# A change to a kernel

A Trainium2 kernel in Tile for eight cores. Each change is traced through the code before it is run; then its result is given, and at the end why.

## The kernel

This version passes the check below. Lines that stand in the diff are not repeated here, as marked.

~~~python
import contextlib
import numpy as np
import ml_dtypes
# ... lines 4 to 12 stand in the diff
    P = 128
    ident = np.eye(P, dtype=np.float32)
    swap = np.zeros((P, P), np.float32)
    for c in range(P):
        swap[c, c ^ 1] = 1.0
    c = np.arange(P)
    m = (c % 8) // 2
    freq = np.exp((2 * m).astype(np.float32) * np.float32(-np.log(10000.0) / 8))
    col = np.arange(512)
    tok = 2 * (col % 256) + col // 256
    ang = tok.astype(np.float32)[None, :] * freq[:, None].astype(np.float32)
    cos = np.cos(ang)
    sin = np.sin(ang) * np.where(c % 2 == 0, -1.0, 1.0)[:, None]
    mask = np.stack([((c % 64) // 8 == i).astype(np.float32) for i in range(8)], 1)
    cws = np.zeros((P, 8, 128), np.float32)
    for e in range(8):
# ... lines 29 to 35 stand in the diff
        o += v.shape[1]
    return np.concatenate(list(parts.values()), 1).astype(ml_dtypes.bfloat16), off
def kernel(tc, ins, outs):
    nc = tc.nc
    V, S, G, T = nc.vector, nc.scalar, nc.gpsimd, nc.tensor
    out = outs[0]
    x = ins["L0_attn_x"]
    cdata, coff = _consts()
    cdram = nc.inline_tensor(cdata, name="kconsts")
    es = contextlib.ExitStack()
    cp = es.enter_context(tc.sbuf_pool(name="cp", bufs=1))
    wp = es.enter_context(tc.sbuf_pool(name="wp", bufs=2))
    pS = es.enter_context(tc.psum_pool(name="pS", bufs=2))
    pU = es.enter_context(tc.psum_pool(name="pU", bufs=1))
    pM = es.enter_context(tc.psum_pool(name="pM", bufs=3))
    def bc(ap, n):
        return ap.unsqueeze(len(ap.shape)).broadcast_to(list(ap.shape) + [n])
    xt = cp.tile([128, 2, 2, 2, 128], BF, name="xt")
    xv = x[:, :, :].rearrange("b (h p t) c -> b h p t c", h=2, t=2)
    K = cp.tile([128, cdata.shape[1]], BF, name="K")
    n1, n2 = coff["cos"][0], coff["cws"][0]
    wq = cp.tile([128, 3, 128], BF, name="wq")
    bq = cp.tile([128, 3], BF, name="bq")
    wl = cp.tile([128, 3], BF, name="wl")
    bl = cp.tile([1, 128], BF, name="bl")
# ... lines 61 to 67 stand in the diff
    nc.sync.dma_start(out=bl[:], in_=ins["L0_attn_b_lepe"][:].rearrange("(o c) -> o c", o=1))
    for h in range(2):
        nc.sync.dma_start(out=xt[:, 1, h], in_=xv[1, h])
    wn = cp.tile([128, 9, 2, 2, 128], BF, name="wn")
    bn = cp.tile([128, 9, 2, 2], BF, name="bn")
    for k, nm in enumerate(("w1", "w3")):
        nc.sync.dma_start(out=wn[:, 0:8, k, :, :],
                          in_=ins["L0_ffn_" + nm][:, :, :].rearrange("e (f s) d -> f e s d", s=2))
        nc.sync.dma_start(out=wn[:, 8, k, :, :],
                          in_=ins["L0_ffn_s" + nm][:, :].rearrange("(f s) d -> f s d", s=2))
    for k, nm in enumerate(("b1", "b3")):
        nc.sync.dma_start(out=bn[:, 0:8, k, :], in_=ins["L0_ffn_" + nm][:, :].rearrange("e (f s) -> f e s", s=2))
        nc.sync.dma_start(out=bn[:, 8, k, :], in_=ins["L0_ffn_s" + nm][:].rearrange("(f s) -> f s", s=2))
    w2n = cp.tile([128, 9, 128], BF, name="w2n")
    nc.sync.dma_start(out=w2n[:, 0:8, :], in_=ins["L0_ffn_w2"][:, :, :].rearrange("e d f -> d e f"))
    nc.sync.dma_start(out=w2n[:, 8, :], in_=ins["L0_ffn_sw2"][:, :])
    nc.sync.dma_start(out=K[:, n2:], in_=cdram[:, n2:])
    gwn = cp.tile([8, 128], BF, name="gwn")
    nc.sync.dma_start(out=gwn[:], in_=ins["L0_ffn_gate_w"][:, :])
    gb = cp.tile([128, 8], BF, name="gb")
    nc.sync.dma_start(out=gb[:], in_=ins["L0_ffn_gate_b"][:].partition_broadcast(128))
    b2a = cp.tile([9, 128], BF, name="b2a")
    nc.sync.dma_start(out=b2a[0:8, :], in_=ins["L0_ffn_b2"][:, :])
    nc.sync.dma_start(out=b2a[8:9, :], in_=ins["L0_ffn_sb2"][:].rearrange("(o f) -> o f", o=1))
    def C(k, lo=0, hi=None):
        o, n = coff[k]
        return K[:, o + lo:o + (n if hi is None else hi)]
    epsc = cp.tile([128, 1], F32, name="epsc")
# ... lines 96 to 101 stand in the diff
    V.memset(xn[:, :, :, :, 127:128], 1.0)
    xnT = cp.tile([128, 2, 2, 258], BF, name="xnT")
    V.memset(xnT[:, :, :, 0:1], 0.0)
    V.memset(xnT[:, :, :, 257:258], 0.0)
    Va = cp.tile([128, 2, 4, 16, 9], BF, name="Va")
    V.memset(Va[:, :, :, :, 8:9], 1.0)
    xTs = [cp.tile([128, 2, 128], BF, name="xTs%d" % i) for i in range(2)]
    for i in range(2):
        V.memset(xTs[i][96:128], 1.0)
    def rstd_pool(st, n):
        r = wp.tile([128, n], F32, name="rp%d" % n)
        G.tensor_scalar(out=r[:], in0=st[:, :, 1], scalar1=1e-5, scalar2=1.0, op0=OP.add, op1=OP.mult)
        G.tensor_tensor(out=r[:], in0=r[:], in1=mh[:, :n], op=OP.pow)
        return r
    def rstd_act(st, n):
        r = wp.tile([128, n], F32, name="ra%d" % n)
        S.activation(r[:], st[:, :, 1], A.Sqrt, bias=epsc[:])
        V.reciprocal(out=r[:], in_=r[:])
        return r
    WQ = cp.tile([128, 6, 128], BF, name="WQ")
    wqp = cp.tile([128, 3, 128], BF, name="wqp")
# ... lines 123 to 128 stand in the diff
        G.tensor_copy(out=wqp[:, 2, 127:128], in_=bq[:, 2:3])
        p = pM.tile([128, 3, 128], BF, name="pmt", tag="pm")
# ... lines 131 to 137 stand in the diff
            G.tensor_scalar(out=dg[:, t, :], in0=C("ident"), scalar1=w3[:, t:t + 1], scalar2=1.0, op0=OP.mult,
                            op1=OP.mult)
        p = pM.tile([128, 3, 128], F32, name="pm", tag="pm")
        for t in range(3):
            T.matmul(p[:, t, :], lhsT=wqp[:, 2, :], rhs=dg[:, t, :], start=True, stop=(t != 1))
            if t == 1:
                T.matmul(p[:, t, :], lhsT=C("e127")[0:1, :], rhs=bl[:], start=False, stop=True)
        V.tensor_copy(out=WQ[:, 3:6, :], in_=p[:])
# ... lines 146 to 159 stand in the diff
        yield
        p = pM.tile([128, 2, 128], BF, name="pmt", tag="pm")
        for t in range(2):
            T.transpose(out=p[:, t, :], in_=xn[:, b, h, t, :], identity=C("ident"))
        V.tensor_copy(out=xnT[:, b, :, 1 + 128 * h:129 + 128 * h], in_=p[:])
        yield
        rhs = xnT[:, b, :, 1 + 128 * h:129 + 128 * h]
        cs, sn = (C(k).rearrange("p (t q) -> p t q", t=2)[:, :, sl] for k in ("cos", "sin"))
        f = {}
        for s in (1, 0):
            p = pM.tile([128, 2, 128], F32, name="pm", tag="pm")
# ... lines 171 to 234 stand in the diff
    gT = cp.tile([128, 8], BF, name="gT")
    wnp = cp.tile([128, 9, 4, 128], BF, name="wnp")
    def ffn_weights():
        for e in range(9):
            w = wn[:, e].rearrange("p k s d -> p (k s) d")
            G.tensor_tensor(out=wnp[:, e, :, 0:127], in0=w[:, :, 0:127], in1=bc(w[:, :, 127], 127), op=OP.subtract)
            G.tensor_copy(out=wnp[:, e, :, 127], in_=bn[:, e].rearrange("p k s -> p (k s)"))
            p = pM.tile([128, 4, 128], BF, name="pmt", tag="pm")
            for q in range(4):
                T.transpose(out=p[:, q, :], in_=wnp[:, e, q, :], identity=C("ident"))
            V.tensor_copy(out=WF[:, e], in_=p[:])
            yield
        for lo, hi in ((0, 5), (5, 9)):
            p = pM.tile([128, 5, 128], BF, name="pmt", tag="pm")
            for e in range(lo, hi):
                T.transpose(out=p[:, e - lo, :], in_=w2n[:, e, :], identity=C("ident"))
            V.tensor_copy(out=W2[:, lo:hi, :], in_=p[:, :hi - lo, :])
            yield
        p = pM.tile([128, 8], BF, name="pmt", tag="pm")
        T.transpose(out=p[:], in_=gwn[:], identity=C("ident")[0:8, 0:8])
# ... lines 255 to 406 stand in the diff
            if not da:
                da = next(a, "end") == "end"
# ... lines 409 to 422 stand in the diff
~~~

## The check

Each version is built for the chip and then run in the instruction-level simulator with its race detector on. The run must end, and the outputs must be finite and agree with the reference within bounds. A version can fail by a data race, a semaphore race, a deadlock, NaN or inf, wrong values, a read of memory that it has not written, or a refusal by the build. The simulator fills memory that was never written with NaN and refuses most reads of bytes that still belong to an earlier tile. Tile gives a tile its slot at its first write; tiles of one tag take their slots in the order in which the code first writes them, while other ready work may be reordered; a deadlock over slots is found when the kernel is built.

## Change 1, to the kernel above

~~~diff
--- before.py
+++ after.py
@@ -4,9 +4,12 @@
 from concourse import mybir
 BF = mybir.dt.bfloat16
 F32 = mybir.dt.float32
+I32 = mybir.dt.int32
 A = mybir.ActivationFunctionType
 OP = mybir.AluOpType
 AX = mybir.AxisListType
+SCALE = float(1.0 / np.sqrt(8.0))
+SAFE_BOUND = 64.0 / SCALE
 def input_shard_spec():
     return {"L0_attn_x": (("core_a", "core_b", "hbm"), None, None)}
 def _consts():
@@ -29,7 +32,8 @@
         cws[e, e, :] = 1.0
     e127 = np.zeros((P, 128), np.float32)
     e127[0, 127] = 1.0
-    parts = dict(ident=ident, swap=swap, mask=mask, e127=e127, cos=cos, sin=sin, cws=cws.reshape(P, 1024))
+    hblk = (c[:, None] // 8 == c[None, :] // 8).astype(np.float32)
+    parts = dict(ident=ident, swap=swap, mask=mask, e127=e127, hblk=hblk, cos=cos, sin=sin, cws=cws.reshape(P, 1024))
     off, o = {}, 0
     for k, v in parts.items():
         off[k] = (o, v.shape[1])
@@ -61,7 +65,7 @@
     nc.sync.dma_start(out=xt[:, 0, 0], in_=xv[0, 0])
     nc.scalar.dma_start(out=wq[:], in_=ins["L0_attn_w_qkv"][:, :].rearrange("(s p) c -> p s c", p=128))
     nc.sync.dma_start(out=xt[:, 0, 1], in_=xv[0, 1])
-    nc.gpsimd.dma_start(out=bq[:], in_=ins["L0_attn_b_qkv"][:].rearrange("(s p) -> p s", p=128))
+    nc.scalar.dma_start(out=bq[:], in_=ins["L0_attn_b_qkv"][:].rearrange("(s p) -> p s", p=128))
     nc.sync.dma_start(out=K[:, :n1], in_=cdram[:, :n1])
     nc.sync.dma_start(out=K[:, n1:n2], in_=cdram[:, n1:n2])
     nc.sync.dma_start(out=wl[:], in_=ins["L0_attn_w_lepe"][:, :, :].rearrange("c o k -> c (o k)"))
@@ -96,6 +100,12 @@
     neg1 = cp.tile([128, 1], F32, name="neg1")
     V.memset(epsc[:], 1e-5)
     V.memset(neg1[:], -1.0)
+    ones = cp.tile([128, 256], BF, name="ones")
+    V.memset(ones[:], 1.0)
+    UP, PO = {}, {}
+    chunks = [(0, 0, (0, 1)), (0, 1, (0, 1)), (1, 0, (0, 1)), (1, 1, (0, 1))]
+    NACT = (0, 2, 4, 6, 8)
+    WARM = 20
     mh = cp.tile([128, 8], F32, name="mh")
     V.memset(mh[:], -0.5)
     xn = cp.tile([128, 2, 2, 2, 128], BF, name="xn")
@@ -123,6 +133,9 @@
     msk = cp.tile([128, 8], F32, name="msk")
     w3 = cp.tile([128, 6], F32, name="w3")
     dg = cp.tile([128, 3, 128], BF, name="dg")
+    safe = cp.tile([128, 1], F32, name="safe")
+    unsafe = cp.tile([1, 1], I32, name="unsafe")
+    a1s = cp.tile([128, 4, 2, 128], BF, name="a1s")
     def attn_weights():
         G.tensor_tensor(out=wqp[:, :, 0:127], in0=wq[:, :, 0:127], in1=bc(wq[:, :, 127], 127), op=OP.subtract)
         G.tensor_scalar(out=wqp[:, 0:2, 127], in0=bq[:, 0:2], scalar1=1.0, scalar2=1.0, op0=OP.add, op1=OP.mult)
@@ -131,7 +144,27 @@
         for s in range(3):
             T.transpose(out=p[:, s, :], in_=wqp[:, s, :], identity=C("ident"))
         S.activation(WQ[:, 0:3, :], p[:], A.Copy)
-        G.tensor_copy(out=msk[:], in_=C("mask"))
+    def bound_scores():
+        ssq = cp.tile([128, 2], F32, name="ssq")
+        junk = cp.tile([128, 128], BF, name="junk")
+        for s in range(2):
+            S.activation(junk[:], wq[:, s, :], A.Square, accum_out=ssq[:, s:s + 1])
+        bsq = cp.tile([128, 2], F32, name="bsq")
+        G.tensor_tensor(out=bsq[:], in0=bq[:, 0:2], in1=bq[:, 0:2], op=OP.mult)
+        ssb = cp.tile([128, 2], BF, name="ssb")
+        G.tensor_tensor(out=ssb[:], in0=bsq[:], in1=ssq[:], op=OP.add)
+        p = pM.tile([128, 2], F32, name="pm", tag="pm")
+        T.matmul(p[:], lhsT=C("hblk"), rhs=ssb[:], start=True, stop=True)
+        S.activation(ssq[:], p[:], A.Sqrt, scale=130.5)
+        G.tensor_scalar(out=ssq[:], in0=ssq[:], scalar1=2.85, scalar2=1.0, op0=OP.add, op1=OP.mult)
+        G.tensor_tensor(out=ssq[:, 0:1], in0=ssq[:, 0:1], in1=ssq[:, 1:2], op=OP.mult)
+        bad = cp.tile([128, 1], BF, name="bad")
+        G.tensor_scalar(out=bad[:], in0=ssq[:, 0:1], scalar1=SAFE_BOUND, scalar2=1.0, op0=OP.is_gt, op1=OP.mult)
+        p = pM.tile([128, 1], F32, name="pm", tag="pm")
+        T.matmul(p[:], lhsT=ones[:, 0:128], rhs=bad[:], start=True, stop=True)
+        V.tensor_scalar(out=safe[:], in0=p[:], scalar1=0.5, scalar2=None, op0=OP.is_lt)
+        V.tensor_scalar(out=unsafe[:], in0=p[0:1, :], scalar1=0.5, scalar2=None, op0=OP.is_gt)
+        G.tensor_scalar(out=msk[:], in0=C("mask"), scalar1=safe[:, 0:1], scalar2=1.0, op0=OP.mult, op1=OP.mult)
     def lepe_weights():
         G.tensor_copy(out=w3[:, 0:3], in_=wl[:])
         for t in range(3):
@@ -146,14 +179,14 @@
         yield
     Qr = cp.tile([128, 2, 2, 256], BF, name="Qr")
     Km = cp.tile([128, 2, 8, 2, 256], BF, name="Km")
-    def front(b, h, use_act):
+    def front(b, h, mode, Qd=None, Kd=None, Vd=None):
         sl = slice(128 * h, 128 * h + 128)
         st6 = wp.tile([128, 2, 6], F32, name="st6")
         st = wp.tile([128, 2, 2], F32, name="st")
         for t in range(2):
             V.bn_stats(out=st6[:, t, :], in_=xt[:, b, h, t, :])
             V.bn_aggr(out=st[:, t, :], in_=st6[:, t, :])
-        r = rstd_act(st, 2) if use_act else rstd_pool(st, 2)
+        r = rstd_act(st, 2) if mode == "first" else rstd_pool(st, 2)
         for t in range(2):
             V.tensor_scalar(out=xn[:, b, h, t, 0:127], in0=xt[:, b, h, t, 0:127], scalar1=st[:, t, 0:1],
                             scalar2=r[:, t:t + 1], op0=OP.subtract, op1=OP.mult)
@@ -171,64 +204,116 @@
             T.matmul(p[:], lhsT=WQ[:, s, :], rhs=rhs, start=True, stop=True)
             ex = wp.tile([128, 2, 128], BF, name="ex")
             S.activation(ex[:], p[:], A.Exp, bias=neg1[:])
-            f[s] = wp.tile([128, 2, 128], BF, name="f")
+            f[s] = wp.tile([128, 2, 128], BF, name="fr%d" % s)
             V.scalar_tensor_tensor(out=f[s][:], in0=ex[:], scalar=1.0, in1=p[:], op0=OP.min, op1=OP.max)
-        yield
+            yield
         for s in (1, 0):
             p2 = pM.tile([128, 2, 128], F32, name="pm", tag="pm")
             T.matmul(p2[:], lhsT=C("swap"), rhs=f[s][:], start=True, stop=True)
-            f1 = wp.tile([128, 2, 128], BF, name="f1")
+            f1 = wp.tile([128, 2, 128], BF, name="f1", bufs=4)
             V.tensor_tensor(out=f1[:], in0=f[s][:], in1=cs, op=OP.mult)
-            f2 = wp.tile([128, 2, 128], BF, name="f2")
+            f2 = wp.tile([128, 2, 128], BF, name="f2", bufs=4)
             V.tensor_tensor(out=f2[:], in0=p2[:], in1=sn, op=OP.mult)
-            if s == 1:
+            if s == 0:
+                V.tensor_tensor(out=Qr[:, b, :, sl] if Qd is None else Qd[:, b, :, sl], in0=f1[:], in1=f2[:],
+                                op=OP.add)
+            elif Kd is not None:
+                V.tensor_tensor(out=Kd[:, b, :, sl], in0=f1[:], in1=f2[:], op=OP.add)
+            else:
                 kr = wp.tile([128, 2, 128], BF, name="kr")
                 V.tensor_tensor(out=kr[:], in0=f1[:], in1=f2[:], op=OP.add)
                 for i in range(8):
-                    if i < 2:
-                        V.tensor_scalar(out=Km[:, b, i, :, sl], in0=kr[:], scalar1=msk[:, i:i + 1], scalar2=None,
-                                        op0=OP.mult)
+                    o = Km[:, b, i, :, sl]
+                    if i < 4:
+                        V.tensor_scalar(out=o, in0=kr[:], scalar1=msk[:, i:i + 1], scalar2=None, op0=OP.mult)
+                    elif mode == "first" and i >= 6:
+                        S.activation(o, kr[:], A.Copy, scale=msk[:, i:i + 1])
                     else:
-                        G.tensor_scalar(out=Km[:, b, i, :, sl], in0=kr[:], scalar1=msk[:, i:i + 1], scalar2=1.0,
-                                        op0=OP.mult, op1=OP.mult)
-            else:
-                V.tensor_tensor(out=Qr[:, b, :, sl], in0=f1[:], in1=f2[:], op=OP.add)
+                        G.tensor_scalar(out=o, in0=kr[:], scalar1=msk[:, i:i + 1], scalar2=1.0, op0=OP.mult,
+                                        op1=OP.mult)
             yield
         p = pM.tile([128, 2, 128], F32, name="pm", tag="pm")
         for t in range(2):
             T.matmul(p[:, t, :], lhsT=xnT[:, b, t, 1 + 128 * h:129 + 128 * h], rhs=WQ[:, 2, :], start=True, stop=True)
-        V.tensor_copy(out=Va[:, b, 2 * h:2 * h + 2, :, 0:8], in_=p[:].rearrange("p t (n d) -> p t n d", d=8))
-        yield
-    UP = {}
-    def attention(b, h):
+        pv = p[:].rearrange("p t (n d) -> p t n d", d=8)
+        if Vd is None:
+            V.tensor_scalar(out=Va[:, b, 2 * h:2 * h + 2, :, 0:8], in0=pv, scalar1=safe[:, 0:1], scalar2=None,
+                            op0=OP.mult)
+        else:
+            V.tensor_copy(out=Vd[:, b, 2 * h:2 * h + 2, :, :], in_=pv)
+        yield
+    def guarded_attention():
+        Q2 = cp.tile([128, 2, 2, 256], BF, name="Q2")
+        K2 = cp.tile([128, 2, 2, 256], BF, name="K2")
+        V2 = cp.tile([128, 2, 4, 16, 8], BF, name="V2")
+        for b in range(2):
+            for h in range(2):
+                drain(front(b, h, "slow", Q2, K2, V2))
+        mk = wp.tile([128, 8], F32, name="mk", bufs=1)
+        V.tensor_copy(out=mk[:], in_=C("mask"))
+        for b in range(2):
+            for i in range(8):
+                km = wp.tile([128, 2, 256], BF, name="km")
+                V.tensor_scalar(out=km[:], in0=K2[:, b], scalar1=mk[:, i:i + 1], scalar2=None, op0=OP.mult)
+                for tt in range(2):
+                    rows = slice(64 * tt, 64 * tt + 64)
+                    hd = 8 * tt + i
+                    for ch in range(4):
+                        h, t = ch // 2, ch % 2
+                        s = pM.tile([128, 512], F32, name="pm", tag="pm")
+                        T.matmul(s[:], lhsT=Q2[rows, b, t, 128 * h:128 * h + 128],
+                                 rhs=km[rows].rearrange("p t q -> p (t q)"), start=True, stop=True,
+                                 tile_position=(64 * tt, 0))
+                        nm = wp.tile([128, 2], F32, name="nm")
+                        V.tensor_reduce(out=nm[:, 0:1], in_=s[:], axis=AX.X, op=OP.max)
+                        V.tensor_scalar(out=nm[:, 0:1], in0=nm[:, 0:1], scalar1=-SCALE, scalar2=None, op0=OP.mult)
+                        e = wp.tile([128, 512], BF, name="es")
+                        S.activation(e[:], s[:], A.Exp, scale=SCALE, bias=nm[:, 0:1], accum_out=nm[:, 1:2])
+                        V.reciprocal(out=nm[:, 1:2], in_=nm[:, 1:2])
+                        pt = pM.tile([128, 4, 128], BF, name="pmt", tag="pm")
+                        for j in range(4):
+                            T.transpose(out=pt[:, j, :], in_=e[:, 128 * j:128 * j + 128], identity=C("ident"))
+                        eT = wp.tile([128, 4, 128], BF, name="eT")
+                        V.tensor_copy(out=eT[:], in_=pt[:])
+                        u = pM.tile([128, 8], F32, name="pm", tag="pm")
+                        for j in range(4):
+                            T.matmul(u[:], lhsT=eT[:, j, :], rhs=V2[:, b, 2 * (j % 2) + j // 2, hd, :],
+                                     start=(j == 0), stop=(j == 3))
+                        V.tensor_scalar(out=a1s[:, 2 * b + h, t, 8 * hd:8 * hd + 8], in0=u[:], scalar1=nm[:, 1:2],
+                                        scalar2=None, op0=OP.mult)
+    def attention(cid):
+        b, h, ts = chunks[cid]
+        nt = len(ts)
+        gn = 4 // nt
         sl = slice(128 * h, 128 * h + 128)
         U = pU.tile([128, 2, 16, 9], F32, name="U")
-        for ii in range(4):
+        n, total = 0, 16 * nt * 4
+        for ii in range(8 // gn):
             for kt in range(4):
                 kh, ktt = kt // 2, kt % 2
-                s = pS.tile([128, 2, 2, 2, 128], F32, name="s")
-                for gp in range(2):
+                s = pS.tile([128, 2, gn, nt, 128], F32, name="s")
+                for g in range(gn):
                     for tt in range(2):
                         rows = slice(64 * tt, 64 * tt + 64)
-                        T.matmul(s[:, tt, gp], lhsT=Km[rows, b, 2 * ii + gp, ktt, 128 * kh:128 * kh + 128],
-                                 rhs=Qr[rows, b, :, sl], start=True, stop=True, tile_position=(64 * tt, 0))
-                e = wp.tile([128, 2, 2, 2, 128], BF, name="e", bufs=3)
-                S.activation(e[:], s[:], A.Exp, scale=float(1.0 / np.sqrt(8.0)))
+                        T.matmul(s[:, tt, g], lhsT=Km[rows, b, gn * ii + g, ktt, 128 * kh:128 * kh + 128],
+                                 rhs=Qr[rows, b, ts[0]:ts[0] + nt, sl], start=True, stop=True,
+                                 tile_position=(64 * tt, 0))
+                e = wp.tile([128, 2, gn, nt, 128], BF, name="e", bufs=4)
+                S.activation(e[:], s[:], A.Exp, scale=SCALE)
                 for tt in range(2):
-                    for gp in range(2):
-                        hd = 8 * tt + 2 * ii + gp
-                        for t in range(2):
-                            first = (ii, kt, tt, gp, t) == (0, 0, 0, 0, 0)
-                            last = (ii, kt, tt, gp, t) == (3, 3, 1, 1, 1)
-                            T.matmul(U[:, t, hd, :], lhsT=e[:, tt, gp, t, :], rhs=Va[:, b, kt, hd, :],
-                                     start=first, stop=last)
+                    for g in range(gn):
+                        hd = 8 * tt + gn * ii + g
+                        for t in range(nt):
+                            T.matmul(U[:, t, hd, :], lhsT=e[:, tt, g, t, :], rhs=Va[:, b, kt, hd, :],
+                                     start=(n == 0), stop=(n == total - 1))
+                            n += 1
                 yield
-        rd = wp.tile([128, 2, 16], F32, name="rd")
-        V.reciprocal(out=rd[:], in_=U[:, :, :, 8])
-        a1 = wp.tile([128, 2, 128], F32, name="a1")
-        V.tensor_tensor(out=a1[:].rearrange("p t (n d) -> p t n d", d=8), in0=U[:, :, :, 0:8], in1=bc(rd[:], 8),
+        rd = wp.tile([128, nt, 16], F32, name="rd")
+        V.reciprocal(out=rd[:], in_=U[:, 0:nt, :, 8])
+        a1 = wp.tile([128, nt, 128], F32, name="a1")
+        V.tensor_tensor(out=a1[:].rearrange("p t (n d) -> p t n d", d=8), in0=U[:, 0:nt, :, 0:8], in1=bc(rd[:], 8),
                         op=OP.mult)
-        UP[b, h] = a1
+        UP[cid] = a1
         yield
     WF = cp.tile([128, 9, 4, 128], BF, name="WF")
     W2 = cp.tile([128, 9, 128], BF, name="W2")
@@ -255,152 +340,184 @@
         V.tensor_copy(out=gT[:], in_=p[:])
         yield
     mine = cp.tile([128, 4, 2, 128], BF, name="mine")
-    def post(b, h, tail):
-        ci = 2 * b + h
-        a1 = UP[b, h]
-        p = pM.tile([128, 2, 128], F32, name="pm", tag="pm")
-        for t in range(2):
+    def post(cid):
+        b, h, ts = chunks[cid]
+        nt = len(ts)
+        a1 = UP[cid]
+        p = pM.tile([128, nt, 128], F32, name="pm", tag="pm")
+        for j, t in enumerate(ts):
             o = 1 + 128 * h
             prv = xnT[:, b, 1, o - 1:o + 127] if t == 0 else xnT[:, b, 0, o:o + 128]
             nxt = xnT[:, b, 1, o:o + 128] if t == 0 else xnT[:, b, 0, o + 1:o + 129]
             for tap, l in enumerate((prv, xnT[:, b, t, o:o + 128], nxt)):
-                T.matmul(p[:, t, :], lhsT=l, rhs=WQ[:, 3 + tap, :], start=(tap == 0), stop=(tap == 2))
+                T.matmul(p[:, j, :], lhsT=l, rhs=WQ[:, 3 + tap, :], start=(tap == 0), stop=False)
+            T.matmul(p[:, j, :], lhsT=C("ident"), rhs=a1s[:, 2 * b + h, t, :], start=False, stop=True)
         V.tensor_tensor(out=a1[:], in0=a1[:], in1=p[:], op=OP.add)
-        st6 = wp.tile([128, 2, 6], F32, name="st6b")
-        st = wp.tile([128, 2, 2], F32, name="stb")
-        for t in range(2):
+        yield
+        st6 = wp.tile([128, nt, 6], F32, name="st6b")
+        st = wp.tile([128, nt, 2], F32, name="stb")
+        for t in range(nt):
             V.bn_stats(out=st6[:, t, :], in_=a1[:, t, :])
             V.bn_aggr(out=st[:, t, :], in_=st6[:, t, :])
-        r = rstd_pool(st, 2)
-        yield
-        x2 = wp.tile([128, 2, 128], F32, name="x2")
-        for t in range(2):
+        r = rstd_pool(st, nt)
+        yield
+        x2 = wp.tile([128, nt, 128], F32, name="x2")
+        for t in range(nt):
             V.tensor_scalar(out=a1[:, t, :], in0=a1[:, t, :], scalar1=st[:, t, 0:1], scalar2=r[:, t:t + 1],
                             op0=OP.subtract, op1=OP.mult)
-        V.tensor_tensor(out=x2[:], in0=a1[:], in1=xt[:, b, h], op=OP.add)
-        st6 = wp.tile([128, 2, 6], F32, name="st6b")
-        st = wp.tile([128, 2, 2], F32, name="stb")
-        for t in range(2):
+        V.tensor_tensor(out=x2[:], in0=a1[:], in1=xt[:, b, h, ts[0]:ts[0] + nt], op=OP.add)
+        yield
+        st6 = wp.tile([128, nt, 6], F32, name="st6b")
+        st = wp.tile([128, nt, 2], F32, name="stb")
+        for t in range(nt):
             V.bn_stats(out=st6[:, t, :], in_=x2[:, t, :])
             V.bn_aggr(out=st[:, t, :], in_=st6[:, t, :])
-        r = rstd_pool(st, 2)
-        yield
-        x2n = wp.tile([128, 2, 128], BF, name="x2n")
-        for t in range(2):
+        r = rstd_pool(st, nt)
+        yield
+        x2n = wp.tile([128, nt, 128], BF, name="x2n")
+        for t in range(nt):
             V.tensor_scalar(out=x2n[:, t, :], in0=x2[:, t, :], scalar1=st[:, t, 0:1], scalar2=r[:, t:t + 1],
                             op0=OP.subtract, op1=OP.mult)
-        p = pM.tile([128, 2, 128], BF, name="pmt", tag="pm")
-        for t in range(2):
+        p = pM.tile([128, nt, 128], BF, name="pmt", tag="pm")
+        for t in range(nt):
             T.transpose(out=p[:, t, :], in_=x2n[:, t, :], identity=C("ident"))
-        xB = xTs[ci % 2]
-        V.tensor_copy(out=xB[0:127], in_=p[0:127])
-        xT = wp.tile([128, 2, 128], BF, name="xT")
+        xB = xTs[cid % 2]
+        V.tensor_copy(out=xB[0:127, 0:nt], in_=p[0:127])
+        xT = wp.tile([128, nt, 128], BF, name="xT")
         V.tensor_copy(out=xT[:], in_=p[:])
         yield
-        p = pM.tile([128, 2, 8], F32, name="pm", tag="pm")
-        for t in range(2):
+        p = pM.tile([128, nt, 8], F32, name="pm", tag="pm")
+        for t in range(nt):
             T.matmul(p[:, t, :], lhsT=xT[:, t, :], rhs=gT[:], start=True, stop=True)
-        mx = wp.tile([128, 2], F32, name="mx")
+        mx = wp.tile([128, nt], F32, name="mx")
         V.tensor_reduce(out=mx[:], in_=p[:], axis=AX.X, op=OP.max)
-        lg = wp.tile([128, 2, 8], F32, name="lg")
+        lg = wp.tile([128, nt, 8], F32, name="lg")
         V.tensor_tensor(out=lg[:], in0=p[:], in1=bc(mx[:], 8), op=OP.subtract)
         S.activation(lg[:], lg[:], A.Exp)
-        sm = wp.tile([128, 2], F32, name="sm")
+        yield
+        sm = wp.tile([128, nt], F32, name="sm")
         V.tensor_reduce(out=sm[:], in_=lg[:], axis=AX.X, op=OP.add)
         V.reciprocal(out=sm[:], in_=sm[:])
         V.tensor_tensor(out=lg[:], in0=lg[:], in1=bc(sm[:], 8), op=OP.mult)
-        bi = wp.tile([128, 2, 8], F32, name="bi")
-        V.tensor_tensor(out=bi[:], in0=lg[:], in1=gb[:].unsqueeze(1).broadcast_to([128, 2, 8]), op=OP.add)
-        tp = wp.tile([128, 2, 8], F32, name="tp")
-        for t in range(2):
+        bi = wp.tile([128, nt, 8], F32, name="bi")
+        V.tensor_tensor(out=bi[:], in0=lg[:], in1=gb[:].unsqueeze(1).broadcast_to([128, nt, 8]), op=OP.add)
+        tp = wp.tile([128, nt, 8], F32, name="tp")
+        for t in range(nt):
             V.max(out=tp[:, t, :], in_=bi[:, t, :])
         V.tensor_tensor(out=bi[:], in0=bi[:], in1=bc(tp[:, :, 1], 8), op=OP.is_ge)
-        cw = wp.tile([128, 2, 9], BF, name="cw")
+        cw = wp.tile([128, nt, 9], BF, name="cw")
         V.memset(cw[:, :, 8:9], 1.0)
         V.tensor_tensor(out=cw[:, :, 0:8], in0=lg[:], in1=bi[:], op=OP.mult)
-        p = pM.tile([9, 2, 128], BF, name="pmt", tag="pm")
-        for t in range(2):
+        yield
+        p = pM.tile([9, nt, 128], BF, name="pmt", tag="pm")
+        for t in range(nt):
             T.transpose(out=p[:, t, :], in_=cw[:, t, :], identity=C("ident"))
-        cwT = wp.tile([9, 256], BF, name="cwT")
+        cwT = wp.tile([9, nt * 128], BF, name="cwT")
         V.tensor_copy(out=cwT[:], in_=p[:].rearrange("p a b -> p (a b)"))
-        yield
-        act = wp.tile([128, 9, 256], BF, name="act")
-        for pr in (4, 0, 1, 2, 3):
-            es_ = (2 * pr, 2 * pr + 1) if pr < 4 else (8,)
-            n = len(es_)
-            hp = wp.tile([128, 2, 2, 256], BF, name="hp")
-            for k, e in enumerate(es_):
-                h1 = pM.tile([128, 2, 256], F32, name="pm", tag="pm")
-                for s in range(2):
-                    T.matmul(h1[:, s, :], lhsT=WF[:, e, s, :], rhs=xB[:], start=True, stop=True)
-                h3 = pM.tile([128, 2, 256], F32, name="pm", tag="pm")
-                for s in range(2):
-                    T.matmul(h3[:, s, :], lhsT=WF[:, e, 2 + s, :], rhs=xB[:], start=True, stop=True)
-                h1c = wp.tile([128, 2, 256], BF, name="h1c")
-                if tail or e % 2 == 0:
+        PO[cid] = (x2, xB, cwT)
+        yield
+    def ffn(cid, nact):
+        b, h, ts = chunks[cid]
+        nt = len(ts)
+        x2, xB, cwT = PO[cid]
+        n = 128 * nt
+        un = 2 // nt
+        act = wp.tile([128, 9, n], BF, name="act")
+        units = [(8,)] + [tuple(range(un * u, un * u + un)) for u in range(8 // un)]
+        groups = [units[0:1]] + [units[1 + 2 * g:3 + 2 * g] for g in range(len(units) // 2)]
+        un_i = 0
+        for gi, grp in enumerate(groups):
+            el = [e for u in grp for e in u]
+            ne = len(el)
+            hp = wp.tile([128, 2, 4 // nt, n], BF, name="hp")
+            k = 0
+            for u in grp:
+                m = len(u)
+                h1 = pM.tile([128, 2, m, n], F32, name="pm", tag="pm")
+                for j, e in enumerate(u):
+                    for s in range(2):
+                        T.matmul(h1[:, s, j, :], lhsT=WF[:, e, s, :], rhs=xB[:, 0:nt], start=True, stop=True)
+                h3 = pM.tile([128, 2, m, n], F32, name="pm", tag="pm")
+                for j, e in enumerate(u):
+                    for s in range(2):
+                        T.matmul(h3[:, s, j, :], lhsT=WF[:, e, 2 + s, :], rhs=xB[:, 0:nt], start=True, stop=True)
+                h1c = wp.tile([128, 2, m, n], BF, name="h1c")
+                if un_i % 9 in nact:
                     S.activation(h1c[:], h1[:], A.Copy)
                 else:
                     V.tensor_copy(out=h1c[:], in_=h1[:])
-                V.tensor_tensor(out=hp[:, :, k, :], in0=h3[:], in1=h1c[:], op=OP.mult)
-                if k + 1 < n:
-                    yield
-            gl = wp.tile([128, 2, 256], BF, name="gl")
-            V.tensor_scalar(out=gl[:, :n], in0=hp[:, 0, :n], scalar1=7.0, scalar2=None, op0=OP.min)
-            th = wp.tile([128, 2, 256], BF, name="th")
-            S.activation(th[:, :n], gl[:, :n], A.Tanh, scale=0.851)
-            ll = wp.tile([128, 2, 256], BF, name="ll")
-            V.tensor_scalar(out=ll[:, :n], in0=hp[:, 1, :n], scalar1=-7.0, scalar2=7.0, op0=OP.max, op1=OP.min)
-            if pr < 4:
-                cwp = pM.tile([128, 2, 256], F32, name="pm", tag="pm")
-                for k, e in enumerate(es_):
+                un_i += 1
+                V.tensor_tensor(out=hp[:, :, k:k + m, :], in0=h3[:], in1=h1c[:], op=OP.mult)
+                k += m
+                yield
+            gl = wp.tile([128, 4 // nt, n], BF, name="gl")
+            V.tensor_scalar(out=gl[:, :ne], in0=hp[:, 0, :ne], scalar1=7.0, scalar2=None, op0=OP.min)
+            th = wp.tile([128, 4 // nt, n], BF, name="th")
+            S.activation(th[:, :ne], gl[:, :ne], A.Tanh, scale=0.851)
+            ll = wp.tile([128, 4 // nt, n], BF, name="ll")
+            V.tensor_scalar(out=ll[:, :ne], in0=hp[:, 1, :ne], scalar1=-7.0, scalar2=7.0, op0=OP.max, op1=OP.min)
+            if gi:
+                cwp = pM.tile([128, 4 // nt, n], F32, name="pm", tag="pm")
+                for k, e in enumerate(el):
                     T.matmul(cwp[:, k, :], lhsT=C("cws")[0:9, 128 * e:128 * e + 128], rhs=cwT[:], start=True, stop=True)
                 V.scalar_tensor_tensor(out=ll[:], in0=ll[:], scalar=1.0, in1=cwp[:], op0=OP.add, op1=OP.mult)
             else:
-                V.tensor_scalar(out=ll[:, :n], in0=ll[:, :n], scalar1=1.0, scalar2=None, op0=OP.add)
-            G.tensor_scalar(out=th[:, :n], in0=th[:, :n], scalar1=0.5, scalar2=0.5, op0=OP.mult, op1=OP.add)
-            G.tensor_tensor(out=th[:, :n], in0=th[:, :n], in1=gl[:, :n], op=OP.mult)
-            V.tensor_tensor(out=act[:, 2 * pr:2 * pr + n, :], in0=ll[:, :n], in1=th[:, :n], op=OP.mult)
+                V.tensor_scalar(out=ll[:, :ne], in0=ll[:, :ne], scalar1=1.0, scalar2=None, op0=OP.add)
+            G.tensor_scalar(out=th[:, :ne], in0=th[:, :ne], scalar1=0.5, scalar2=0.5, op0=OP.mult, op1=OP.add)
+            G.tensor_tensor(out=th[:, :ne], in0=th[:, :ne], in1=gl[:, :ne], op=OP.mult)
+            e0 = el[0]
+            V.tensor_tensor(out=act[:, e0:e0 + ne, :], in0=ll[:, :ne], in1=th[:, :ne], op=OP.mult)
             yield
-        p = pM.tile([128, 2, 128], F32, name="pm", tag="pm")
-        for t in range(2):
+        p = pM.tile([128, nt, 128], F32, name="pm", tag="pm")
+        for t in range(nt):
             T.matmul(p[:, t, :], lhsT=cwT[:, 128 * t:128 * t + 128], rhs=b2a[:], start=True, stop=False)
             for e in (8, 0, 1, 2, 3, 4, 5, 6, 7):
                 T.matmul(p[:, t, :], lhsT=act[:, e, 128 * t:128 * t + 128], rhs=W2[:, e, :], start=False, stop=(e == 7))
-        st6 = wp.tile([128, 2, 6], F32, name="st6b")
-        st = wp.tile([128, 2, 2], F32, name="stb")
-        for t in range(2):
+        st6 = wp.tile([128, nt, 6], F32, name="st6b")
+        st = wp.tile([128, nt, 2], F32, name="stb")
+        for t in range(nt):
             V.bn_stats(out=st6[:, t, :], in_=p[:, t, :])
             V.bn_aggr(out=st[:, t, :], in_=st6[:, t, :])
-        r = rstd_pool(st, 2)
-        y = wp.tile([128, 2, 128], F32, name="y")
-        for t in range(2):
+        r = rstd_pool(st, nt)
+        y = wp.tile([128, nt, 128], F32, name="y")
+        for t in range(nt):
             V.tensor_scalar(out=y[:, t, :], in0=p[:, t, :], scalar1=st[:, t, 0:1], scalar2=r[:, t:t + 1],
                             op0=OP.subtract, op1=OP.mult)
-        V.tensor_tensor(out=mine[:, ci], in0=x2[:], in1=y[:], op=OP.add)
-        send(ci)
+        V.tensor_tensor(out=mine[:, 2 * b + h, ts[0]:ts[0] + nt], in0=x2[:], in1=y[:], op=OP.add)
+        send(cid)
         yield
     every = cp.tile([128, 4, 8, 256], BF, name="every")
-    def send(ci):
-        cc.remote_dma_broadcast_einops(every[:, ci], mine[:, ci].rearrange("p t c -> p (t c)"),
-                                       remote_sem=cc.sems[ci], repeat="R p f -> S p R f")
-    def store(ci):
-        b, h = ci // 2, ci % 2
-        cc.wait_inc(cc.sems[ci], 16, acquire=[every[:, ci]])
-        nc.sync.dma_start(out=out[:, :, :].rearrange("(r b) (h p t) c -> b h p r (t c)", b=2, h=2, t=2)[b, h],
-                          in_=every[:, ci])
+    def send(cid):
+        b, h, ts = chunks[cid]
+        lo, hi = 128 * ts[0], 128 * (ts[-1] + 1)
+        ci = 2 * b + h
+        cc.remote_dma_broadcast_einops(every[:, ci, :, lo:hi], mine[:, ci, ts[0]:ts[-1] + 1].rearrange("p t c -> p (t c)"),
+                                       remote_sem=cc.sems[cid], repeat="R p f -> S p R f")
+    def store(cid):
+        b, h, ts = chunks[cid]
+        ci = 2 * b + h
+        cc.wait_inc(cc.sems[cid], 16, acquire=[every[:, ci]])
+        ov = out[:, :, :].rearrange("(r b) (h p t) c -> b h p r t c", b=2, h=2, t=2)[b, h]
+        ev = every[:, ci].rearrange("p r (t c) -> p r t c", t=2)
+        if len(ts) == 2:
+            nc.sync.dma_start(out=ov.rearrange("p r t c -> p r (t c)"), in_=every[:, ci])
+        else:
+            nc.sync.dma_start(out=ov[:, :, ts[0]], in_=ev[:, :, ts[0]])
     def drain(g):
         for _ in g:
             pass
-    def weave(main, side, every=1):
-        done = False
-        for n, _ in enumerate(main):
-            if not done and n % every == 0:
+    def weave(main, side, ratio):
+        done, acc = False, 0.0
+        for _ in main:
+            acc += ratio
+            while acc >= 1.0 and not done:
+                acc -= 1.0
                 done = next(side, "end") == "end"
         if not done:
             drain(side)
     def chain(*gs):
         for g in gs:
-            yield from g
+            yield from (g() if callable(g) else g)
     def par(a, b):
         da = db = False
         while not (da and db):
@@ -409,14 +526,24 @@
             if not db:
                 db = next(b, "end") == "end"
             yield
-    with tc.collective(replica_groups=[list(range(8))], shared_outs=[every[:]], sems=4) as cc:
+    with tc.collective(replica_groups=[list(range(8))], shared_outs=[every[:]], sems=len(chunks)) as cc:
+        G.memset(a1s[:], 0.0)
+        pw = pU.tile([128, 2, 16, 9], F32, name="U")
+        for _ in range(WARM):
+            T.matmul(pw[:].rearrange("p t n d -> p (t n d)")[:, 0:256], lhsT=ones[:, 0:128], rhs=ones[:, 0:256],
+                     start=True, stop=True)
         attn_weights()
-        drain(par(front(0, 0, True), front(0, 1, True)))
-        weave(attention(0, 0), chain(lepe_weights(), front(1, 0, False), front(1, 1, False), ffn_weights()))
-        weave(attention(0, 1), post(0, 0, False))
-        weave(attention(1, 0), post(0, 1, False))
-        weave(attention(1, 1), post(1, 0, False))
-        drain(post(1, 1, True))
-        for ci in range(4):
-            store(ci)
+        bound_scores()
+        drain(par(front(0, 0, "first"), front(0, 1, "first")))
+        bad = nc.values_load(unsafe[0:1, 0:1], min_val=0, max_val=1, skip_runtime_bounds_check_because="0 or 1")
+        with tc.If(bad == 1, preferred_fallthrough_block=False):
+            guarded_attention()
+        weave(attention(0), chain(lepe_weights(), front(1, 0, ""), front(1, 1, ""), ffn_weights()), 2.0)
+        full = lambda c: chain(post(c), lambda: ffn(c, NACT))
+        weave(attention(1), full(0), 1.6)
+        weave(attention(2), full(1), 1.6)
+        weave(attention(3), full(2), 1.6)
+        drain(chain(post(3), lambda: ffn(3, range(9))))
+        for c in range(len(chunks)):
+            store(c)
     es.close()
~~~

### Trace

1. Hunks in order.
- Constants `I32`, `SCALE`, `SAFE_BOUND`; a `hblk` block in `parts`.
- The `bq` load moves from the gpsimd queue to the scalar queue.
- `ones`, `UP`, `PO`, `chunks`, `NACT`, `WARM` appear; also tiles `safe`, `unsafe`, `a1s`.
- `msk` moves out of `attn_weights` into the new `bound_scores`, which uses tag `pm`.
- `front` takes `mode` and destinations; tags `fr0`, `fr1`; `f1`, `f2` with four slots; an extra yield.
- `guarded_attention` is new and runs under `tc.If`.
- `attention`, `post`, `ffn`, `send`, `store` are indexed by chunk.
- `weave` takes a ratio; the driver gains a warm-up in tag `U`, the branch, and the new order.

2. Constants. `hblk` stands before `cos`, so it lies below `n1 = coff["cos"][0]` and the load `K[:, :n1]` brings it. `n2` still marks `cws`. The `bq` load keeps its shape and its bf16 tile. Does it need a cast, which HWDGE cannot do? The sibling loads of `wq` and `bl` go into bf16 tiles on scalar and sync; nothing shown gives the bias another dtype.

3. PSUM space. With `ts=(0,1)`, `nt=2` and `gn=2`, so `s` is 2·2·2·128·4 = 4096 bytes, two banks, in two slots: four banks. `U` is 2·16·9·4 = 1152 bytes, one bank. `pM` has three slots; `h1` is 2·1·256·4 = 2048, `cwp` 2·256·4 = 2048, the guarded `s` 2048. The sum is eight banks exactly, as before.

4. Warm-up. `pw` takes the only slot of `U`; 20 matmuls write columns 0–255 of 288 from `ones`, set by `V.memset`. Nothing reads `pw`. Can its bits spoil the later `U`? In `attention` the first matmul has `start=(n == 0)`, and the Trainium skill (PSUM) states that this clears the bits of the whole bank on the written quadrants. The other columns then overwrite at first touch. Trips: 4·4·2·2·2 = 128, and `total` = 16·2·4 = 128, so `stop` falls on n=127. Closed.

5. `bound_scores`. `ssq[:, 0]` and `ssq[:, 1]` are written by two Square passes with `accum_out`, before `ssb` reads them. `bsq` and `ssb` are on GpSimd with SBUF operands only. The `hblk` matmul goes to `pm`, ScalarE takes Sqrt into `ssq`, GpSimd forms `bad`, and a ones matmul gives every partition the count. VectorE reads `p` twice into `safe` and `unsafe`; one engine, so no two-reader bank conflict. `msk` is written before any `front` reads it. No GpSimd instruction touches PSUM.

6. Does the bound hold? The feature is `max(min(exp(p-1),1), p)` with p equal to the projection plus one, so a head's norm is at most the projection norm plus √8 = 2.83, below 2.85. The factor 130.5 covers a normalised row plus the bias column. Products above 64/SCALE = 181 are flagged; below that exp stays under e^64, finite in bf16 and fp32. Whether the data is flagged cannot be told, so both branches have to be right.

7. Flagged branch, main path. `safe`=0 makes `msk` zero, so `Km` is zero, scores 0, e=1. `Va[..., 0:8]` is multiplied by `safe`, thus zero, while column 8 keeps its 1.0; the denominator is 512 and `a1` = 0. `post` adds `ident.T @ a1s`, which is `a1s`. In the other branch `a1s` is zero from `G.memset`. No unwritten byte is read either way.

8. Guarded path. `s` has queries on partitions and 512 key columns laid out t·256 + 128·h + p. Block j is therefore t=j//2, h=j%2, and `V2` is indexed `2*(j%2)+j//2` = 2h+t, matching `2*h:2*h+2` in `front`. For j=1: h=1, t=0, index 2. For j=3: index 3. Head `8*tt+i` agrees with rows 64·tt and the mask `(c%64)//8`. `nm[:, 1:2]` is filled by `accum_out` before the reciprocal. The maximum on VectorE precedes the Exp on ScalarE through `nm[:, 0:1]`, so the two reads of the `s` bank are ordered. Each score matmul has its own `pm` tile, so two row tiles do not meet in one bank. `mk` is a fresh copy, not the zeroed `msk`.

9. Does rerunning `front` in the branch damage anything? It rewrites `xn` and `xnT` with the same normalisation through `rstd_pool`; `Qd`, `Kd` and `Vd` divert the other outputs. `xt[:, 1]` has its load earlier in the code. `unsafe` is loaded after `bound_scores`, and is 0 or 1. The semaphores around the branch are generated rather than written here.

10. Slots in `front`. In `par`, two fronts run: first trips write `fr1` twice, next `fr0` twice, two slots each, all live until the rotation. `f1`, `f2` with four slots cover two fronts of two. `kr`, `ex`, `st` have two. Every `pm` tile is consumed in the step that makes it, so no slot cycle forms. On ScalarE, `scale=msk[:, i:i+1]` is a per-partition SBUF pointer, which the Trainium skill (ScalarE) allows.

11. `post` and `ffn`. For each j the taps start at tap 0, and the identity matmul stops; j=0 completes its additions before j=1 clears bits, and clearing leaves data. `units` are (8,), (0,)…(7,); `groups` are the first, then four pairs. Group 0 has `ne`=1, the others fill two. `act[:, e0:e0+ne]` covers 0–8 once. `x2`, `xB`, `cwT` live from `post(c)` to `ffn(c)`; two slots alternate, and each `weave` drains its side before the next. The lambda for `ffn` runs after `post` fills `PO`, and `UP[c]` is set when `attention(c)` is exhausted.

12. Send and store. `lo, hi` = 0, 256, `ci` = `cid`, four semaphores for four chunks, each awaited once for 16. The store takes the `len(ts) == 2` arm, the earlier layout. SBUF growth is `a1s` 2 KiB, `Q2`, `K2` 2 KiB each, `V2` 1 KiB and small tiles.

13. Weighing. No place followed to a failure. The riskiest new access is the branch's rewrite of `xnT` and `a1s` beside later readers; it closes on the code order and on the block being scheduled as one unit. The remaining doubt is the branch build and the flagged arithmetic. The forecast is a pass.

Verdict before the run: it passes the check (chance of passing: 77 in 100).

### Result

The version passed the check.

## Why change 1 passed

A near version deadlocked:

~~~text
concourse.bass_interp.DeadlockException: Deadlock detected!
Tile cw_4833 (needed by I-4834, InstMemset from kernel.py::409) is waiting for a slot of tag 'cw' (without tag= or offset=, a tile's tag is its name) of pool 'wp' (bufs=2); all of that tag's slots are held by cw_3841, cw_4337.
Tile f1_290 (needed by I-291, InstTensorTensor from kernel.py::214) is waiting for a slot of tag 'f1' (without tag= or offset=, a tile's tag is its name) of pool 'wp' (bufs=2); all of that tag's slots are held by f1_268, f1_274.
[cut]
~~~

From that version to this one:

~~~diff
--- before.py
+++ after.py
@@ -205,5 +205,5 @@
             ex = wp.tile([128, 2, 128], BF, name="ex")
             S.activation(ex[:], p[:], A.Exp, bias=neg1[:])
-            f[s] = wp.tile([128, 2, 128], BF, name="f%d" % s)
+            f[s] = wp.tile([128, 2, 128], BF, name="fr%d" % s)
             V.scalar_tensor_tensor(out=f[s][:], in0=ex[:], scalar=1.0, in1=p[:], op0=OP.min, op1=OP.max)
             yield
@@ -211,7 +211,7 @@
             p2 = pM.tile([128, 2, 128], F32, name="pm", tag="pm")
             T.matmul(p2[:], lhsT=C("swap"), rhs=f[s][:], start=True, stop=True)
-            f1 = wp.tile([128, 2, 128], BF, name="f1")
+            f1 = wp.tile([128, 2, 128], BF, name="f1", bufs=4)
             V.tensor_tensor(out=f1[:], in0=f[s][:], in1=cs, op=OP.mult)
-            f2 = wp.tile([128, 2, 128], BF, name="f2")
+            f2 = wp.tile([128, 2, 128], BF, name="f2", bufs=4)
             V.tensor_tensor(out=f2[:], in0=p2[:], in1=sn, op=OP.mult)
             if s == 0:
~~~

The easiest place to break is tag sharing in `front`. `f[s] = wp.tile([128, 2, 128], BF, name="fr%d" % s)` gives the feature tiles tags `fr1` and `fr0`; the products keep their own tag in `f1 = wp.tile([128, 2, 128], BF, name="f1", bufs=4)`.

In the near version `name="f%d" % s` yields "f1" for s=1, the tag of the product tile, and that tag had two slots. `par(front(0, 0, "first"), front(0, 1, "first"))` makes both fronts write their s=1 feature before either makes a product, so these are `f1_268` and `f1_274`: they stand six ids apart, which is one feature trip of three tiles and three instructions, where a product trip makes more. The next tile, `f1_290`, is written by `V.tensor_tensor(out=f1[:], in0=f[s][:], in1=cs, op=OP.mult)`, which reads a feature holding one of those slots. That slot cannot be released before its reader has run, and the reader waits for a slot. The message states that all slots are held and that a tile's tag defaults to its name.

The wait on `cw` is likely fall-out further down the program. This version separates the tags, so each front's `fr1` holds one of two slots and a product finds a free `f1` slot. The rename alone, with the products still at two slots, was not run. For the near version Tile produced no program.

On a chip. No chip run of this version is shown, and a pass in the simulator leaves that open.

The trace in hindsight. The forecast was right. Step 10 decided it: it gave `fr1` and `fr0` two slots each and the products four, though it did not notice that a feature named "f1" would share the product's tag, and step 13 named `xnT` and `a1s` as riskiest instead. Step 12 is false at "`V2` 1 KiB": 2·4·16·8 bf16 elements are 2048 bytes, 2 KiB. Its "small tiles" also passes over `km`, `es` and `eT`, 2 KiB each over two slots, and the fourth slot of `e`, another 2 KiB. The pass settles that the build accepts the `tc.If` arm and the SBUF total. It does not show that the arm was taken, so the flagged arithmetic of steps 7 and 8 rests on the code. Step 2 rested on an unprinted input dtype.

To carry over. When a tile is renamed with a formatted name in Tile, expand the name for every loop value and compare it with the other names of the pool; then count the live tiles of that tag when two generators are interleaved.
